# A change to a kernel

A Trainium2 kernel in raw Bass. Each change is traced through the code before it is run; then its result is given, and at the end why.

## The inputs

The reference program's inputs, by name, type and shape:

~~~text
L0_attn_x: float32 [2, 512, 256]
L0_attn_Wqkv: float32 [768, 256]
L0_attn_bqkv: float32 [768]
L0_attn_Wout: float32 [256, 256]
L0_attn_bout: float32 [256]
L0_ffn_router_w: float32 [8, 256]
L0_ffn_w_gate_up: float32 [8, 256, 1024]
L0_ffn_w_down: float32 [8, 512, 256]
L0_ffn_shared_gate_up: float32 [256, 1024]
L0_ffn_shared_down: float32 [512, 256]
~~~

## The kernel

This version passes the check below. Parts that the changes do not touch are left out, as marked.

~~~python
from contextlib import ExitStack
import concourse.bass as bass
from concourse import mybir
ALU = mybir.AluOpType
ACT = mybir.ActivationFunctionType
AX = mybir.AxisListType
F32 = mybir.dt.float32
F32R = mybir.dt.float32r
BF16 = mybir.dt.bfloat16
U32 = mybir.dt.uint32
ENGINE = mybir.EngineType
P = 128
NEG = -1e30
EPS = 1e-5
class Banks:
    def __init__(self, units, turns):
        self.names = [n for n, _ in units]
        self.index = {n: i for i, n in enumerate(self.names)}
        self.who = dict(units)
        self.banks = [banks[i % len(banks)] for count, banks in turns for i in range(count)]
        assert len(self.banks) == len(units)
    def bank(self, name):
        return self.banks[self.index[name]]
    def filled(self, name):
        return self.index[name] + 1
    def emptied(self, name, engine):
        return sum(engine in self.who[n] for n in self.names[: self.index[name] + 1])
    def before(self, name):
        i = self.index[name]
        same = [j for j in range(i) if self.banks[j] == self.banks[i]]
        return self.names[same[-1]] if same else None
def build_block(nc, x, Wqkv, bqkv, Wout, bout, router_w, w_gate_up, w_down, shared_gate_up, shared_down, out):
    NB, S, D = x.shape
    H, HD = 16, 16
    NT = NB * S // P
    TB = S // P
    KC = D // P
    E, _, F2 = w_gate_up.shape
    F = F2 // 2
    FC = F // P
    SLOTS = NT + E - 1
    NG = 4
    SCALE = float(HD) ** -0.5
    assert (D, HD, S, TB, KC, E, F) == (256, 16, 512, 4, 2, 8, 512)
    ctx = ExitStack()
    with ctx:
        def sem(name):
            return ctx.enter_context(nc.semaphore(name))
        BASE = 16544
        KB = 1024
        def at(name, shape, dt, offset):
            return nc.alloc_sbuf_tensor_at(name, shape, dt, offset=BASE + offset)
        ROW = 2 * D + 1
        row_sb = at("row_sb", [P, NT, ROW], F32, -32)
        x_sb = row_sb[:, :, 0:D]
# ... lines 56 to 103 left out
        def little(name, shape, dt, size):
            t = at(name, shape, dt, small[0])
            n = size
            for k in shape[1:]:
                n *= k
            small[0] += (n + 31) // 32 * 32
            return t
        ident = little("ident", [P, P], F32, 4)
        ident_b = little("ident_b", [P, P], BF16, 2)
        mask = little("mask", [P, P], BF16, 2)
        mT_hi = little("mT_hi", [16, P], F32R, 4)
        mT_lo = little("mT_lo", [16, P], F32R, 4)
# ... lines 116 to 154 left out
        ps = ctx.enter_context(nc.psum_tensor("ps", [P, 8, 512], F32))
# ... lines 156 to 159 left out
        xs_dram = nc.dram_tensor("xs_dram", (SLOTS * P, ROW), F32).ap()
        ysh_dram = nc.dram_tensor("ysh_dram", (SLOTS * P, D), F32).ap()
        x_loaded = [sem(f"x_loaded{b}") for b in range(NB)]
        w_loaded = sem("w_loaded")
        bias_loaded = sem("bias_loaded")
        bo_loaded = sem("bo_loaded")
        wgu_loaded = sem("wgu_loaded")
# ... lines 167 to 181 left out
        prep_dve = sem("prep_dve")
        m_filled = sem("m_filled")
        m_reduced = sem("m_reduced")
        mT_filled = sem("mT_filled")
# ... lines 186 to 195 left out
        sh_hi = sem("sh_hi")
        sh_lo = sem("sh_lo")
        post_filled = sem("post_filled")
        post_act = sem("post_act")
        post_dve = sem("post_dve")
        hT_hi_ready = sem("hT_hi_ready")
        hT_lo_ready = sem("hT_lo_ready")
# ... lines 203 to 217 left out
        LAG = 3
        M_BANKS = 11
        def qk_units(b, mts):
            return [(f"QK{b}{mt}", "AD") for mt in mts]
        def v_units(b):
            return [(f"V{b}{i}", "D") for i in range(2)]
        def op_units(b, pairs, alone=False):
            return [u for p in pairs for u in ((f"SQ{b}{p}", "D" if p % 2 and not alone else "A"),
                                               (f"SK{b}{p}", "A" if alone else "AD"))]
        x_units = [[(f"X{b}{kc}", "AD") for kc in range(KC)] for b in range(NB)]
        first_units = [(f"W{i}", "AD") for i in range(3)] + [("WO", "AD"), ("RW", "AD")]
        first_units += x_units[0] + qk_units(0, range(4)) + v_units(0) + x_units[1] + op_units(0, (0, 1))
        n_in_eight = len(first_units)
        first_units += v_units(1)
        mixed_units = [op_units(0, (2, 3), True) + qk_units(1, (0, 2)) + op_units(0, (4, 5), True),
                       op_units(0, (6, 7), True) + qk_units(1, (1, 3)) + op_units(1, (0, 1, 2), True),
                       op_units(1, (3, 4)) + op_units(1, (5, 6, 7), True)]
        assert len(mixed_units) == LAG
        prep_units = first_units + [u for units in mixed_units for u in units]
        prep = Banks(prep_units, [(n_in_eight, range(8)), (len(prep_units) - n_in_eight, (0, 1, 2, 3, 6))])
        LAST_PREP = prep_units[-1][0]
        def mixed(g, i):
            units = mixed_units[g]
            return [name for name, _ in units[len(units) * i // M_BANKS:len(units) * (i + 1) // M_BANKS]]
        def attn_out_units(b):
            return [(f"A{b}{kc}", "AD") for kc in range(KC)] + [(f"OP{b}{i}", "D") for i in range(2)]
        def router_units(b):
            return [(f"X{b}{kc}", "AD") for kc in range(KC)] + [(f"R{b}", "D")]
        def hidden_units(b, fts):
            return [(f"{n}{b}{ft}", who) for ft in fts for n, who in (("G", "A"), ("U", "D"))]
        def down_units(b):
            return [(f"DN{b}{i}", "A") for i in range(2)]
        post_units = attn_out_units(0) + router_units(0)
        n_early = len(post_units)
        post_units += attn_out_units(1)[:2] + hidden_units(0, [0]) + attn_out_units(1)[2:]
        post_units += hidden_units(0, [1, 2, 3]) + down_units(0)[:1] + router_units(1)[:KC]
        post_units += down_units(0)[1:] + router_units(1)[KC:]
        post_units += hidden_units(1, [0])[:1] + [("RK", "D")] + hidden_units(1, [0])[1:]
        post_units += hidden_units(1, [1, 2, 3]) + down_units(1)
        post_units += [("xt0", "AD"), ("g0", "A"), ("u0", "D"), ("xt1", "AD")]
        for s in range(SLOTS):
            if s + 1 < SLOTS:
                post_units += [(f"g{s + 1}", "A")]
            post_units += [(f"ht{s}", "A")]
            if s + 2 < SLOTS:
                post_units += [(f"xt{s + 2}", "AD")]
            if s + 1 < SLOTS:
                post_units += [(f"u{s + 1}", "D")]
            post_units += [(f"dn{s}", "D")]
        post = Banks(post_units, [(n_early, (4, 5)), (len(post_units) - n_early, range(8))])
        GROUPS = NB * NG
        def m_plan():
            return [([0], 3), ([1], 3), ([2], 3), ([3], 3), ([0], 2), ([1], 2), ([2], 2), ([3], 2),
                    ([0, 2], 1), ([1, 3], 1), ([0, 2, 1, 3], 0)]
        def st_plan(u):
            if u < 2:
                return [(2 * u + i, 0, i, 0) for i in range(2)]
            if u < 4:
                return [(2 * (u - 2) + i, kt, i, c) for i in range(2) for kt, c in ((3, 0), (1, P))]
            return [(2 * i + k, 2, i, 256 * k) for i in range(2) for k in range(2)]
        def pt_place(j, kt):
            for u in range(5):
                for j2, kt2, i, c in st_plan(u):
                    if (j2, kt2) == (j, kt):
                        return u, 512 * i + c
        def slot_owners(engine):
            return nc.values_load_multi_w_load_instructions(
                own_u[0:1, 0:SLOTS], engines=(engine,), min_val=0, max_val=E - 1,
                skip_runtime_bounds_check_because="own_u is clamped to 0..E-1 when it is written")[1]
        def owned_half(e, half):
            return wgu_sb[:, bass.ds(e * (KC * F2), KC * F2)].rearrange("p (k n) -> p k n", k=KC)[:, :, F * half:F * half + F]
        MT_ORDER = [2 * (j % 2) + j // 2 for j in range(4)]
        block = ctx.enter_context(nc.Block())
        def row_broadcast(ap, lo, n):
            return bass.AP(tensor=ap.tensor, offset=lo, ap=[[0, P], [1, n]])
        @block.sync
        def _(sp):
            for b in range(NB):
                sp.dma_start(x_sb[:, TB * b:TB * b + TB, :], x[b].rearrange("(t p) d -> p t d", p=P)) \
                    .then_inc(x_loaded[b], 16)
            sp.wait_ge(x_loaded[1], 16)
            sp.wait_ge(w_loaded, 64)
            sp.wait_ge(zero_ready, 1)
            for rows, width in ((xs_dram, ROW), (ysh_dram, D)):
                sp.dma_start(rows.rearrange("(s p) d -> p s d", p=P),
                             zero_sb[:, 0:width].unsqueeze(1).to_broadcast([P, SLOTS, width])).then_inc(slots_zeroed, 16)
            wgu_v = wgu_sb[:, :].rearrange("p (e k n) -> p e k n", e=E, k=KC)
            def load_wgu(experts):
                for e in experts:
                    sp.dma_start(wgu_v[:, e, :, :], w_gate_up[e].rearrange("(k p) n -> p k n", p=P)).then_inc(wgu_loaded, 16)
            for g in range(GROUPS):
                b, gi = divmod(g, NG)
                sp.wait_ge(mT_act, g + 1)
                sp.wait_ge(mT_dve, g + 1)
                for par in range(2):
                    for row, src in ((48, mT_hi), (49, mT_lo)):
                        r = 64 * par + row
                        dst = q_op[b][r:r + 1, 2 * gi:2 * gi + 2, :].bitcast(F32)
                        sp.dma_start(dst.rearrange("o j (t k) -> o (j t) k", k=P),
                                     src[8 * par:8 * par + 8, :].bitcast(F32)).then_inc(max_placed, 16)
                if g == LAG - 1:
                    sp.wait_ge(prep_filled, len(prep_units))
                    sp.wait_ge(prep_dve, prep.emptied(LAST_PREP, "D"))
                    sp.wait_ge(prep_act, prep.emptied(LAST_PREP, "A"))
                if LAG - 1 <= g < LAG + 2:
                    load_wgu((2 * (g - LAG + 1), 2 * (g - LAG + 1) + 1))
                if g == 5:
                    sp.wait_ge(st_filled, 5 * NG)
                    sp.dma_start(sgu_raw[:, :, :], shared_gate_up.rearrange("(k p) n -> p k n", p=P)).then_inc(shared_loaded, 16)
                    sp.dma_start(sdn_raw[:, :, :], shared_down.rearrange("(k p) n -> p k n", p=P)).then_inc(shared_loaded, 16)
                    load_wgu((E - 1,))
                    sp.dma_start(bo_bc[:, :], row_broadcast(bout, 0, D)).then_inc(bo_loaded, 16)
            sp.wait_ge(st_filled, 5 * GROUPS)
            wdn_v = wdn_sb[:, :].rearrange("p (e k n) -> p e k n", e=E, k=FC)
            for e in range(E):
                sp.dma_start(wdn_v[:, e, :, :], w_down[e].rearrange("(k p) n -> p k n", p=P)).then_inc(wdn_loaded, 16)
            sp.wait_ge(post_filled, post.filled("U03"))
            load_wgu((E - 2,))
            sp.wait_ge(scattered, 16 * NT)
            def load_rows(s):
                if s >= 5:
                    sp.wait_ge(final_ready, s - 4)
                sp.dma_start(xin[:, s % 5, :], xs_dram[s * P:s * P + P, :]).then_inc(xin_loaded[s % 5], 16)
            def load_shared(s):
                if s >= 2:
                    sp.wait_ge(post_dve, post.emptied(f"dn{s - 2}", "D"))
                sp.dma_start(ysh_in[:, s % 2, :], ysh_dram[s * P:s * P + P, :]).then_inc(ysh_loaded[s % 2], 16)
            for s in range(5):
                load_rows(s)
            sp.wait_ge(ysh_scattered, 16 * NT)
            for s in range(2):
                load_shared(s)
# ... lines 350 to 355 left out
        def _(pool):
            steps = 0
            def step(ins):
                nonlocal steps
                steps += 1
                ins.then_inc(pool_step, 1)
# ... lines 362 to 370 left out
            def rstd_of(tiles):
                nonlocal norms
                norms += 1
                pool.wait_ge(var_ready, norms)
                pool.tensor_tensor(rstd[:, tiles], var_e[:, tiles], mhalf[:, tiles], ALU.pow).then_inc(rstd_ready, 1)
            rstd_of(slice(0, TB))
            pool.iota(left_sb, [[-P, NT]], base=NT * P, channel_multiplier=-1,
                      allow_small_or_imprecise_dtypes=True).then_inc(consts_ready, 1)
            step(pool.memset(sel[:, :, :, :].bitcast(F32), 0.0))
            step(pool.memset(mask[:, :], 0.0))
            step(pool.memset(ident_b[:, :], 0.0))
            step(pool.memset(k_rows[:, :], 1.0))
            step(pool.memset(v_sb[:, :, :, 16:32], 1.0))
            pool.wait_ge(pool_step, steps)
            sel_v = sel[:, :, :, :].rearrange("p m h (r x) -> p m (h r) x", r=2)
            for m, part in ((0, 0), (0, 2), (1, 1), (2, 0), (2, 1), (3, 2)):
                view = sel_v[:, m, :, 16 * part:16 * part + 16]
                step(pool.affine_select(out=view, in_=view.bitcast(F32), compare_op=ALU.not_equal, fill=1.0,
                                        base=0, pattern=[[-16, 8], [-1, 16]], channel_multiplier=1))
            step(pool.affine_select(out=ident_b[:, :], in_=ident_b[:, :], compare_op=ALU.not_equal, fill=1.0,
                                    base=0, pattern=[[-1, P]], channel_multiplier=1))
            step(pool.affine_select(out=mask[:, :], in_=mask[:, :], compare_op=ALU.is_ge, fill=NEG,
                                    base=0, pattern=[[-1, P]], channel_multiplier=1))
            step(pool.affine_select(out=k_rows[:, 0:1], in_=k_rows[:, 0:1], compare_op=ALU.is_ge, fill=0.0,
# ... lines 395 to 425 left out
            step(pool.memset(ones_e[:, :], 1.0))
            step(pool.iota(desc[:, :], [[-1, E]], base=E, channel_multiplier=0, allow_small_or_imprecise_dtypes=True))
            step(pool.iota(thr[:, :], [[P, E]], base=0, channel_multiplier=0, allow_small_or_imprecise_dtypes=True))
            step(pool.iota(slot_no[:, :], [[1, 16]], base=0, channel_multiplier=0, allow_small_or_imprecise_dtypes=True))
            pool.wait_ge(pool_step, steps)
            pool.affine_select(out=lt_b[:, :], in_=lt_b[:, :], compare_op=ALU.is_gt, fill=0.0, base=0,
# ... lines 432 to 437 left out
                pool.wait_ge(gated_ready, t + 1)
                pool.indirect_dma_start(xs_dram, bass.IndirectOffsetOnAxis(pos_u[:, t:t + 1], 0),
                                        row_sb[:, t, :], None).then_inc(scattered, 16)
            pool.wait_ge(xin_loaded[1], 16)
            for t in range(NT):
                pool.wait_ge(post_act, post.emptied(f"DN{t // TB}{t % TB // 2}", "A"))
                pool.indirect_dma_start(ysh_dram, bass.IndirectOffsetOnAxis(pos_u[:, t:t + 1], 0),
                                        ysh_sb[:, t, :], None).then_inc(ysh_scattered, 16)
            out_rows = out.rearrange("b s d -> (b s) d")
            for s in range(SLOTS):
                i, y, rows = s % NT, ysl[:, s % 4, :], xin[:, s % 5, :]
                pool.wait_ge(xin_loaded[s % 5], 16 * (s // 5 + 1))
                step(pool.tensor_scalar(dest_u[:, s:s + 1], rows[:, 2 * D:ROW], -1.0, float(NT * P), ALU.mult, ALU.add))
                rstd_of(slice(i, i + 1))
                pool.wait_ge(last_norm_ready, s + 1)
                pool.tensor_tensor(y, y, rows[:, 0:D], ALU.add).then_inc(final_ready, 1)
                pool.wait_ge(final_ready, s + 1)
                pool.indirect_dma_start(out_rows, bass.IndirectOffsetOnAxis(dest_u[:, s:s + 1], 0), ysl[:, s % 4, :], None,
                                        bounds_check=NT * P - 1, oob_is_err=False).then_inc(out_scattered[s % 4], 16)
            for i in range(4):
                pool.wait_ge(out_scattered[i], 16 * ((SLOTS - i + 3) // 4))
        @block.scalar
        def _(act):
            act.dma_start(wqkv_raw[:, :, :], Wqkv.rearrange("(r p) d -> p r d", p=P)).then_inc(w_loaded, 16)
            act.dma_start(wout_raw[:, :, :], Wout.rearrange("(r p) d -> p r d", p=P)).then_inc(w_loaded, 16)
            act.dma_start(rw_sb[0:E, :], router_w).then_inc(w_loaded, 16)
            act.dma_start(bqk_raw[0:4, :], bqkv[0:2 * D].rearrange("(m p) -> m p", p=P)).then_inc(w_loaded, 16)
            act.dma_start(bv_bc[:, :], row_broadcast(bqkv, 2 * D, D)).then_inc(bias_loaded, 16)
            def prep_unit(name, out_ap, in_ap, **kw):
                act.wait_ge(prep_filled, prep.filled(name))
                act.activation(out_ap, in_ap, ACT.Identity if kw else ACT.Copy, **kw).then_inc(prep_act, 1)
            wT_f = wT_hi[:, :, :].rearrange("p k n -> p (k n)")
            for i in range(3):
                prep_unit(f"W{i}", wT_f[:, 512 * i:512 * i + 512], ps[:, prep.bank(f"W{i}"), :])
            prep_unit("WO", woT_hi[:, :, :].rearrange("p k n -> p (k n)"), ps[:, prep.bank("WO"), :])
            act.wait_ge(prep_filled, prep.filled("RW"))
            act.activation(bqk[:, :], ps[:, prep.bank("RW"), KC * E:KC * E + 4], ACT.Copy).then_inc(bias_loaded, 1)
            prep_unit("RW", rwT[:, :, 0, :], ps[:, prep.bank("RW"), 0:KC * E].rearrange("p (k e) -> p k e", k=KC))
            act.wait_ge(bias_loaded, 17)
            def prepare(name):
                kind, b, i = name[:-2], int(name[-2]), int(name[-1])
                bank = ps[:, prep.bank(name), :]
                if kind == "X":
                    prep_unit(name, tT_hi[:, i, S * b:S * b + S], bank)
                if kind == "QK":
                    prep_unit(name, qk_hi[:, i, :], bank, bias=bqk[:, i:i + 1])
                if kind == "SQ" and prep.who[name] == "A":
                    prep_unit(name, q_op[b][:, i, :], bank)
                if kind == "SK":
                    act.wait_ge(prep_filled, prep.filled(name))
                    if prep.who[name] == "A":
                        act.activation(k_op[b][1][:, i, :], bank, ACT.Identity, bias=k_ones[:, 1:2], scale=k_rows[:, 1:2])
                    prep_unit(name, k_op[b][0][:, i, :], bank, bias=k_ones[:, 0:1], scale=k_rows[:, 0:1])
            for name, _ in first_units[5:]:
                if name == "SQ00":
                    act.wait_ge(consts_ready, 3)
                prepare(name)
            def exps(g, u):
                n = 5 * g + u
                act.wait_ge(st_filled, n + 1)
                if n == 0:
                    act.wait_ge(slots_zeroed, 32)
                if g >= 1:
                    act.wait_ge(pv_done, 4 * (g - 1) + (1, 1, 3, 3, 4)[u])
                act.activation(pT[:, u, :], st_ps[n % 2].rearrange("p i c -> p (i c)"), ACT.Exp, scale=SCALE) \
                    .then_inc(exp_done, 1)
            def oT_copy(g):
                act.wait_ge(pv_done, 4 * g + 4)
                if g >= 2:
                    act.wait_ge(o_filled, g - 1)
                act.activation(oT_sb[:, g % 2, :], o_ps, ACT.Copy).then_inc(oT_copied, 1)
            def max_hi(g):
                act.wait_ge(mT_filled, g + 1)
                if g >= 1:
                    act.wait_ge(max_placed, 64 * g)
                act.activation(mT_hi[:, :], t_ps[0:16, 0:P], ACT.Copy, scale=-1.0).then_inc(mT_act, 1)
            def shared_hi(cs):
                for c in cs:
                    act.wait_ge(shared_loaded, 32)
                    if c < 4:
                        k, half = divmod(c, 2)
                        o, r = (w[:, k, 512 * half:512 * half + 512] for w in (sgu_hi, sgu_raw))
                    else:
                        o, r = (w[:, 2 * (c - 4):2 * (c - 4) + 2, :] for w in (sdn_hi, sdn_raw))
                    act.activation(o, r, ACT.Copy).then_inc(sh_hi, 1)
            def post_unit(name, out_ap, in_ap, func=ACT.Copy):
                act.wait_ge(post_filled, post.filled(name))
                return act.activation(out_ap, in_ap, func).then_inc(post_act, 1)
            def transposed_hi(b, name):
                for kc in range(KC):
                    post_unit(f"{name}{b}{kc}", rowT_hi[b][:, kc, :], ps[:, post.bank(f"{name}{b}{kc}"), :])
# ... lines 529 to 553 left out
            def shared_hidden(b, ft):
                post_unit(f"G{b}{ft}", silu_sb[:, ft % 2, :], ps[:, post.bank(f"G{b}{ft}"), :], ACT.Silu)
            def shared_hidden_hi(b, ft):
                act.wait_ge(post_dve, post.emptied(f"U{b}{ft}", "D"))
                if b == 1:
                    act.wait_ge(post_filled, post.filled("DN01"))
                act.activation(hT_hi[:, ft, :], h_sb[:, ft % 2, :], ACT.Copy).then_inc(hT_hi_ready, 1)
            def shared_units(b, fts):
                for ft in fts:
                    if b or ft >= 2:
                        bb, ff = (b, ft - 2) if ft >= 2 else (b - 1, ft + 2)
                        act.wait_ge(post_dve, post.emptied(f"U{bb}{ff}", "D"))
                    shared_hidden(b, ft)
                    if ft >= 1:
                        shared_hidden_hi(b, ft - 1)
                    if ft == FC - 1:
                        shared_hidden_hi(b, ft)
            def shared_down(b, i):
                name = f"DN{b}{i}"
                post_unit(name, ysh_sb[:, TB * b + 2 * i:TB * b + 2 * i + 2, :].rearrange("p t d -> p (t d)"),
                          ps[:, post.bank(name), :])
            def apply_norm(dst, src, tiles, n):
                act.wait_ge(shift_ready, n)
                for t in tiles:
                    act.activation(dst[:, t, :], src[:, t, :], ACT.Identity, bias=shift[:, t:t + 1], scale=rstd[:, t:t + 1]) \
                        .then_inc(act_normed, 1)
# ... lines 580 to 582 left out
            shared_units(0, [3])
            apply_norm(tok_sb, x_sb, range(TB + 2, 2 * TB), 2)
            shared_down(0, 0)
            transposed_hi(1, "X")
# ... lines 587 to 590 left out
            def slot_xT(s):
                if s >= 2:
                    act.wait_ge(post_filled, post.filled(f"u{s - 2}"))
                post_unit(f"xt{s}", xinT_hi[:, s % 2, :, :].rearrange("p k t -> p (k t)"),
                          ps[:, post.bank(f"xt{s}"), 0:KC * P])
            def slot_silu(s):
                if s >= 2:
                    act.wait_ge(post_dve, post.emptied(f"u{s - 2}", "D"))
                else:
                    act.wait_ge(post_dve, post.emptied(f"U1{FC - 2 + s}", "D"))
                post_unit(f"g{s}", silu_sb[:, s % 2, :], ps[:, post.bank(f"g{s}"), :], ACT.Silu)
            def slot_weights(s, e, half):
                act.wait_ge(post_filled, post.filled(f"{'gu'[half]}{s - 2}" if s >= 2 else f"U1{FC - 1}"))
                act.activation(wsl_hi[s % 2][:, :, F * half:F * half + F], owned_half(e, half), ACT.Copy) \
                    .then_inc(wsl_hi_ready, 1)
            def slot_hT(s):
                if s >= 2:
                    act.wait_ge(post_filled, post.filled(f"dn{s - 2}"))
                post_unit(f"ht{s}", rhT[:, s % 2, :, :].rearrange("p k t -> p (k t)"), ps[:, post.bank(f"ht{s}"), :])
# ... lines 610 to 633 left out
        def _(dve):
            steps = 0
            def step(ins):
                nonlocal steps
                steps += 1
                return ins.then_inc(dve_step, 1)
            def settle():
                dve.wait_ge(dve_step, steps)
            norms = 0
            def norm_stats(src, tiles):
                nonlocal norms
                for t in tiles:
                    step(dve.bn_stats(stats[:, t, :], src[:, t, :]))
                settle()
                for t in tiles:
                    step(dve.bn_aggr(mv[:, t, :], stats[:, t, :]))
                settle()
                lo, hi = tiles[0], tiles[-1] + 1
                dve.tensor_scalar(var_e[:, lo:hi], mv[:, lo:hi, 1], EPS, None, ALU.add).then_inc(var_ready, 1)
                norms += 1
            def norm_apply(dst, src, t):
                return dve.tensor_scalar(dst[:, t, :], src[:, t, :], mv[:, t, 0:1], rstd[:, t:t + 1],
                                         ALU.subtract, ALU.mult)
            def batch_tiles(b):
                return list(range(TB * b, TB * b + TB))
            def prep_lo(name, out_ap, hi_ap, n=512):
                dve.wait_ge(prep_act, prep.emptied(name, "A"))
                dve.tensor_tensor(out_ap, ps[:, prep.bank(name), 0:n], hi_ap, ALU.subtract).then_inc(prep_dve, 1)
            def first_norm(b):
                dve.wait_ge(x_loaded[b], 16)
                norm_stats(x_sb, batch_tiles(b))
                dve.wait_ge(rstd_ready, norms)
                for t in batch_tiles(b):
                    norm_apply(tok_sb, x_sb, t).then_inc(norm_ready, 1)
            first_norm(0)
            wT_fh = wT_hi[:, :, :].rearrange("p k n -> p (k n)").bitcast(F32)
# ... lines 670 to 709 left out
            def maxima(g, banks):
                for i in banks:
                    heads, qt = m_plan()[i]
                    n = M_BANKS * g + i
                    w = P * (qt + 1)
                    dve.wait_ge(m_filled, n + 1)
                    if g >= 2:
                        dve.wait_ge(mT_filled, g - 1)
                    c = 4 * MT_ORDER[heads[0]] + qt
                    dve.tensor_reduce(rmax[:, g % 2, c:c + 4 * (len(heads) - 1) + 1:4],
                                      m_ps[n % 2][:, 0:w * len(heads)].rearrange("p (h c) -> p h c", c=w),
                                      AX.X, ALU.max).then_inc(m_reduced, 1)
            def max_lo(g):
                dve.wait_ge(mT_act, g + 1)
                dve.scalar_tensor_tensor(out=mT_lo[:, :], in0=t_ps[0:16, 0:P], scalar=-1.0,
                                         in1=mT_hi[:, :].bitcast(F32), op0=ALU.mult, op1=ALU.subtract) \
                    .then_inc(mT_dve, 1)
            def normalise(g):
                b, gi = divmod(g, NG)
                dve.wait_ge(o_filled, g + 1)
                blocks = t_ps.rearrange("p (q j c) -> p q j c", q=TB, j=4)
                settle()
                step(dve.reciprocal(orec[:, :].rearrange("p (q j) -> p q j", j=4), blocks[:, :, :, HD]))
                settle()
                dst = tok_sb[:, TB * b:TB * b + TB, 64 * gi:64 * gi + 64].rearrange("p q (j d) -> p q j d", d=HD)
                dve.tensor_tensor(dst, blocks[:, :, :, 0:HD],
                                  orec[:, :].rearrange("p (q j) -> p q j", j=4).unsqueeze(3).to_broadcast([P, TB, 4, HD]),
                                  ALU.mult).then_inc(o_normed, 1)
            def transposed_lo(b, name):
                for kc in range(KC):
                    unit = f"{name}{b}{kc}"
                    dve.wait_ge(post_act, post.emptied(unit, "A"))
                    dve.tensor_tensor(rowT_lo[b][:, kc, :], ps[:, post.bank(unit), :],
                                      rowT_hi[b][:, kc, :].bitcast(F32), ALU.subtract).then_inc(post_dve, 1)
            def projected(b):
                dve.wait_ge(bo_loaded, 16)
                for i in range(2):
                    name = f"OP{b}{i}"
                    t = TB * b + 2 * i
                    dve.wait_ge(post_filled, post.filled(name))
                    dve.tensor_tensor(tok_sb[:, t:t + 2, :], ps[:, post.bank(name), :].rearrange("p (t d) -> p t d", t=2),
                                      bo_bc[:, :].unsqueeze(1).to_broadcast([P, 2, D]), ALU.add).then_inc(post_dve, 1)
                dve.wait_ge(post_dve, post.emptied(f"OP{b}1", "D"))
                norm_stats(tok_sb, batch_tiles(b))
            def residual(b):
                dve.wait_ge(rstd_ready, norms)
                for t in batch_tiles(b):
                    step(norm_apply(tok_sb, tok_sb, t))
                settle()
                for t in batch_tiles(b):
                    step(dve.tensor_tensor(x_sb[:, t, :], x_sb[:, t, :], tok_sb[:, t, :], ALU.add))
                settle()
                norm_stats(x_sb, batch_tiles(b))
            def second_norm(b, tiles):
                dve.wait_ge(rstd_ready, norms)
                for t in tiles:
                    norm_apply(tok_sb, x_sb, t).then_inc(norm_ready, 1)
            def norm_shift(tiles):
                lo, hi = tiles[0], tiles[-1] + 1
                dve.wait_ge(rstd_ready, norms)
                dve.scalar_tensor_tensor(out=shift[:, lo:hi], in0=mv[:, lo:hi, 0], scalar=-1.0, in1=rstd[:, lo:hi],
                                         op0=ALU.mult, op1=ALU.mult).then_inc(shift_ready, 1)
            def residual_shared(b):
                for i, t in enumerate(batch_tiles(b)):
                    dve.wait_ge(act_normed, i + 1)
                    step(dve.tensor_tensor(x_sb[:, t, :], x_sb[:, t, :], tok_sb[:, t, :], ALU.add))
                settle()
                norm_stats(x_sb, batch_tiles(b))
            def take_logits(b):
                name = f"R{b}"
                dve.wait_ge(post_filled, post.filled(name))
                dve.tensor_reduce(logits[:, TB * b:TB * b + TB, :],
                                  ps[:, post.bank(name), 0:2 * TB * E].rearrange("p (t h e) -> p t e h", h=2, e=E),
                                  AX.X, ALU.add).then_inc(post_dve, 1)
            def shared_lo(n):
                for c in n:
                    dve.wait_ge(sh_hi, c + 1)
                    if c < 4:
                        k, half = divmod(c, 2)
                        o, r, h = (w[:, k, 512 * half:512 * half + 512] for w in (sgu_lo, sgu_raw, sgu_hi))
                    else:
                        o, r, h = (w[:, 2 * (c - 4):2 * (c - 4) + 2, :] for w in (sdn_lo, sdn_raw, sdn_hi))
                    dve.tensor_tensor(o, r, h.bitcast(F32), ALU.subtract).then_inc(sh_lo, 1)
            for s in range(LAG):
                for i in range(M_BANKS):
# ... lines 795 to 823 left out
            def shared_hidden(b, ft):
                name = f"U{b}{ft}"
                dve.wait_ge(post_filled, post.filled(name))
                dve.wait_ge(post_act, post.emptied(f"G{b}{ft}", "A"))
                if ft >= 2 or b:
                    dve.wait_ge(hT_hi_ready, FC * b + ft - 1)
                    dve.wait_ge(hT_lo_ready, FC * b + ft - 1)
                dve.tensor_tensor(h_sb[:, ft % 2, :], ps[:, post.bank(name), :], silu_sb[:, ft % 2, :], ALU.mult) \
                    .then_inc(post_dve, 1)
            def shared_hidden_lo(b, ft):
                dve.wait_ge(hT_hi_ready, FC * b + ft + 1)
                dve.tensor_tensor(hT_lo[:, ft, :], h_sb[:, ft % 2, :], hT_hi[:, ft, :].bitcast(F32), ALU.subtract) \
                    .then_inc(hT_lo_ready, 1)
            def routing():
                e_bc = [P, NT, E]
                dve.wait_ge(post_dve, post.emptied("R1", "D"))
                dve.wait_ge(rconsts_ready, 1)
                dve.tensor_reduce(top[:, :], logits[:, :, :], AX.X, ALU.max).then_inc(top_ready, 1)
                dve.wait_ge(top_ready, 1)
                step(dve.tensor_tensor(hit[:, :, :], logits[:, :, :], top[:, :].unsqueeze(2).to_broadcast(e_bc), ALU.is_equal))
                settle()
                step(dve.tensor_tensor(hit[:, :, :], hit[:, :, :], desc[:, :].unsqueeze(1).to_broadcast(e_bc), ALU.mult))
                settle()
                step(dve.tensor_reduce(first[:, :], hit[:, :, :], AX.X, ALU.max))
                settle()
                step(dve.tensor_tensor(onehot[:, :, :], hit[:, :, :], first[:, :].unsqueeze(2).to_broadcast(e_bc), ALU.is_equal))
                settle()
                dve.tensor_copy(onehot_b[:, :, :], onehot[:, :, :]).then_inc(onehot_ready, 1)
            def slots():
# ... lines 853 to 855 left out
                counts = bank[:, NT * E:NT * E + E]
                step(dve.tensor_tensor(over[:, :, :], counts.unsqueeze(2).to_broadcast([P, E, E]),
                                       thr[:, :].unsqueeze(1).to_broadcast([P, E, E]), ALU.is_gt))
                settle()
                step(dve.tensor_reduce(n_tiles[:, :], over[:, :, :], AX.X, ALU.add))
# ... lines 861 to 864 left out
                settle()
                dve.scalar_tensor_tensor(out=where[:, :, :], in0=base_t[:, :].unsqueeze(1).to_broadcast([P, NT, E]),
                                         scalar=float(P), in1=ranks, op0=ALU.mult, op1=ALU.add).then_inc(post_dve, 1)
                dve.wait_ge(post_dve, post.emptied("RK", "D"))
                step(dve.tensor_tensor(where[:, :, :], where[:, :, :], onehot[:, :, :], ALU.mult))
                settle()
                step(dve.tensor_reduce(pos_f[:, :], where[:, :, :], AX.X, ALU.add))
                settle()
                dve.tensor_copy(pos_u[:, :], pos_f[:, :]).then_inc(pos_ready, 1)
                step(dve.tensor_tensor(past[:, :, :], ends[:, :].unsqueeze(1).to_broadcast([P, 16, E]),
                                       slot_no[:, :].unsqueeze(2).to_broadcast([P, 16, E]), ALU.is_le))
                settle()
                step(dve.tensor_reduce(own_f[:, :], past[:, :, :], AX.X, ALU.add))
                settle()
                dve.tensor_scalar(own_u[:, :], own_f[:, :], float(E - 1), None, ALU.min).then_inc(owner_ready, 1)
            def gated():
                dve.wait_ge(gate_ready, 1)
                for t in range(NT):
                    dve.tensor_scalar(tok_sb[:, t, :], tok_sb[:, t, :], gate[:, t:t + 1], None, ALU.mult) \
                        .then_inc(gated_ready, 1)
            def shared_units(b, fts):
                for ft in fts:
                    shared_hidden(b, ft)
                    if ft >= 1:
                        shared_hidden_lo(b, ft - 1)
                    if ft == FC - 1:
                        shared_hidden_lo(b, ft)
            take_logits(0)
            transposed_lo(1, "A")
            shared_units(0, [0])
            projected(1)
            shared_units(0, [1])
            norm_shift(batch_tiles(1))
            shared_units(0, [2])
            residual_shared(1)
            shared_units(0, [3])
            norm_shift(batch_tiles(1)[2:])
            second_norm(1, batch_tiles(1)[:2])
            transposed_lo(1, "X")
            take_logits(1)
            routing()
            gated()
            slots()
            shared_units(1, [0])
            shared_units(1, [1, 2, 3])
            def slot_mul(s):
                name = f"u{s}"
                dve.wait_ge(post_filled, post.filled(name))
                dve.wait_ge(post_act, post.emptied(f"g{s}", "A"))
                if s >= 2:
                    dve.wait_ge(post_filled, post.filled(f"ht{s - 2}"))
                else:
                    dve.wait_ge(hT_lo_ready, NB * FC)
                dve.tensor_tensor(h_sb[:, s % 2, :], ps[:, post.bank(name), :], silu_sb[:, s % 2, :], ALU.mult) \
                    .then_inc(post_dve, 1)
            def take_output(s):
                i, y = s % NT, ysl[:, s % 4, :]
                if s == 0:
                    dve.wait_ge(scattered, 16 * NT)
                if s >= 4:
                    dve.wait_ge(out_scattered[s % 4], 16 * (s // 4))
                dve.wait_ge(ysh_loaded[s % 2], 16 * (s // 2 + 1))
                dve.wait_ge(post_filled, post.filled(f"dn{s}"))
                dve.tensor_tensor(y, ps[:, post.bank(f"dn{s}"), 0:D], ysh_in[:, s % 2, :], ALU.add).then_inc(post_dve, 1)
                dve.wait_ge(post_dve, post.emptied(f"dn{s}", "D"))
                step(dve.bn_stats(stats[:, i, :], y))
                settle()
# ... lines 932 to 934 left out
            def last_norm(s):
                i, y = s % NT, ysl[:, s % 4, :]
                dve.wait_ge(rstd_ready, norms + s + 1)
                dve.tensor_scalar(y, y, mv[:, i, 0:1], rstd[:, i:i + 1], ALU.subtract, ALU.mult).then_inc(last_norm_ready, 1)
            def slot_xT_lo(s):
                if s >= 2:
                    dve.wait_ge(post_filled, post.filled(f"u{s - 2}"))
                name = f"xt{s}"
                dve.wait_ge(post_act, post.emptied(name, "A"))
                dve.tensor_tensor(xinT_lo[:, s % 2, :, :].rearrange("p k t -> p (k t)"), ps[:, post.bank(name), 0:KC * P],
                                  xinT_hi[:, s % 2, :, :].rearrange("p k t -> p (k t)").bitcast(F32), ALU.subtract) \
                    .then_inc(post_dve, 1)
            def slot_weights_lo(s, e, half):
                cols = slice(F * half, F * half + F)
                dve.wait_ge(wsl_hi_ready, 2 * s + half + 1)
                dve.tensor_tensor(wsl_lo[s % 2][:, :, cols], owned_half(e, half),
                                  wsl_hi[s % 2][:, :, cols].bitcast(F32), ALU.subtract).then_inc(wsl_lo_ready, 1)
# ... lines 952 to 978 left out
        def _(pe):
            def mm(o, lhsT, rhs, start, stop):
                return pe.matmul(o, lhsT, rhs, start=start, stop=stop)
            def split_mm(o, pairs, start=True, stop=True):
                n, total = 0, 3 * len(pairs)
                for (a_hi, a_lo), (b_hi, b_lo) in pairs:
                    for a, c in ((a_hi, b_hi), (a_hi, b_lo), (a_lo, b_hi)):
                        last = mm(o, a, c, start and n == 0, stop and n == total - 1)
                        n += 1
                return last
            def enter_prep(name):
                prev = prep.before(name)
                if prev:
                    for engine, s in (("A", prep_act), ("D", prep_dve)):
                        if engine in prep.who[prev]:
                            pe.wait_ge(s, prep.emptied(prev, engine))
                return ps[:, prep.bank(name), :]
# ... lines 996 to 1013 left out
            def hl(hi, lo, *index):
                return hi[index], lo[index]
            every = slice(None)
            def prepare(name):
# ... lines 1018 to 1036 left out
                if kind in ("SQ", "SK"):
                    m = 0 if kind == "SQ" else 2
                    mt = m + i // 4
                    bank = enter_prep(name)
                    pe.wait_ge(consts_ready, 3)
                    pe.wait_ge(prep_dve, prep.emptied(f"QK{b}{mt}", "D"))
                    mm(bank, sel[:, m, i % 4, :], qk_hi[:, mt, :], True, False)
                    last = mm(bank, sel[:, m + 1, i % 4, :], qk_lo[:, mt, :], False, True)
                last.then_inc(prep_filled, 1)
            for name, _ in first_units[5:]:
                prepare(name)
            def prepared(name):
                pe.wait_ge(prep_act, prep.emptied(name, "A"))
                pe.wait_ge(prep_dve, prep.emptied(name, "D"))
            def m_scores(g, banks):
                b, gi = divmod(g, NG)
                if banks[0] == 0:
                    prepared(f"SK{b}{2 * gi + 1}")
                for i in banks:
                    heads, qt = m_plan()[i]
                    n = M_BANKS * g + i
                    if n >= 2:
                        pe.wait_ge(m_reduced, n - 1)
                    w = P * (qt + 1)
                    for k, j in enumerate(heads):
                        pair = 2 * gi + j // 2
                        mm(m_ps[n % 2][:, w * k:w * k + w], q_op[b][:, pair, qt * P:qt * P + P],
                           k_op[b][j % 2][:, pair, 0:w], k == 0, False)
                    diagonal = m_ps[n % 2][:, 0:w * len(heads)].rearrange("p (h c) -> p h c", c=w)[:, :, w - P:w]
                    mm(diagonal, ident_b[:, :], mask[:, :].unsqueeze(1).to_broadcast([P, len(heads), P]), False, True).then_inc(m_filled, 1)
            def max_transpose(g):
                pe.wait_ge(m_reduced, M_BANKS * (g + 1))
                if g >= LAG + 1:
                    pe.wait_ge(o_normed, g - LAG)
                pe.transpose(t_ps[0:16, 0:P], rmax[:, g % 2, :], ident[:, :]).then_inc(mT_filled, 1)
            def st_scores(g, u):
                b, gi = divmod(g, NG)
                n = 5 * g + u
                if u == 0:
                    pe.wait_ge(max_placed, 64 * (g + 1))
                if n == 0:
                    prepared(LAST_PREP)
                if n >= 2:
                    pe.wait_ge(exp_done, n - 1)
                opened = set()
                plan = st_plan(u)
                for k, (j, kt, i, c) in enumerate(plan):
                    pair = 2 * gi + j // 2
                    w = S - kt * P
                    closes = all(i2 != i for _, _, i2, _ in plan[k + 1:])
                    last = mm(st_ps[n % 2][:, i, c:c + w], k_op[b][j % 2][:, pair, kt * P:kt * P + P],
                              q_op[b][:, pair, kt * P:S], i not in opened, closes)
                    opened.add(i)
                last.then_inc(st_filled, 1)
            def pv(g, kt, units):
                b, gi = divmod(g, NG)
                pe.wait_ge(causal_done, 5 * g + units)
                if kt == 0 and g >= 1:
                    pe.wait_ge(oT_copied, g)
                for j in range(4):
                    u, c = pt_place(j, kt)
                    w = S - kt * P
                    last = pe.matmul(o_ps[32 * j:32 * j + 32, kt * P:S], v_sb[:, TB * b + kt, 4 * gi + j, :],
                                     pT[:, u, c:c + w], start=kt == 0, stop=kt == 2, tile_position=(0, 32 * j))
                last.then_inc(pv_done, 1)
            def o_transposes(g):
                pe.wait_ge(oT_copied, g + 1)
                pe.wait_ge(mT_dve, min(g + LAG + 1, GROUPS))
                if g >= 1:
                    pe.wait_ge(o_normed, g)
                for qt in range(TB):
                    last = pe.transpose(t_ps[:, P * qt:P * qt + P], oT_sb[:, g % 2, P * qt:P * qt + P], ident[:, :])
                last.then_inc(o_filled, 1)
            def enter_post(name):
                prev = post.before(name)
                if prev:
                    for engine, s in (("A", post_act), ("D", post_dve)):
                        if engine in post.who[prev]:
                            pe.wait_ge(s, post.emptied(prev, engine))
                return ps[:, post.bank(name), :]
            def transposed(b, name):
                for kc in range(KC):
                    bank = enter_post(f"{name}{b}{kc}")
                    for i in range(TB):
                        last = pe.transpose(bank[:, P * i:P * i + P], tok_sb[:, TB * b + i, kc * P:kc * P + P], ident[:, :])
                    last.then_inc(post_filled, 1)
            def out_projection(b):
                for i in range(2):
                    bank = enter_post(f"OP{b}{i}")
                    pe.wait_ge(post_dve, post.emptied(f"A{b}1", "D"))
                    for n in range(2):
                        c = P * (2 * i + n)
                        last = split_mm(bank[:, D * n:D * n + D],
                                        [(hl(rowT_hi[b], rowT_lo[b], every, kc, slice(c, c + P)),
                                          hl(woT_hi, woT_lo, every, kc, every)) for kc in range(KC)])
                    last.then_inc(post_filled, 1)
            def router(b):
                bank = enter_post(f"R{b}")
                pe.wait_ge(post_dve, post.emptied(f"X{b}1", "D"))
                for i in range(TB):
                    for kc in range(KC):
                        toks = slice(i * P, i * P + P)
                        mm(bank[:, 2 * E * i:2 * E * i + 2 * E], rowT_hi[b][:, kc, toks],
                           rwT[:, kc, :, :].rearrange("p h e -> p (h e)"), kc == 0, False)
                        last = mm(bank[:, 2 * E * i:2 * E * i + E], rowT_lo[b][:, kc, toks], rwT[:, kc, 0, :],
                                  False, kc == KC - 1)
                last.then_inc(post_filled, 1)
            for s in range(LAG):
# ... lines 1145 to 1150 left out
            for s in range(LAG, GROUPS + LAG + 1):
# ... lines 1152 to 1190 left out
                if s == GROUPS + 2:
                    pe.wait_ge(norm_ready, TB * NB + TB)
                    transposed(0, "X")
                if on_m:
                    m_scores(m, (9, 10))
            def ranks():
                bank = enter_post("RK")
                pe.wait_ge(onehot_ready, 1)
                oh = onehot_b[:, :, :].rearrange("p t e -> p (t e)")
                mm(bank[:, 0:NT * E], lt_b[:, :], oh, True, False)
                for k in range(1, NT):
                    mm(bank[:, E * k:NT * E], ones_b[:, :], oh[:, 0:(NT - k) * E], False, False)
                for k in range(NT):
                    last = mm(bank[:, NT * E:NT * E + E], ones_b[:, :], oh[:, E * k:E * k + E], False, k == NT - 1)
                last.then_inc(post_filled, 1)
            def hidden_half(b, ft, n):
                c = F * n + ft * P
                split_mm(enter_post(f"{'GU'[n]}{b}{ft}"),
                         [(hl(sgu_hi, sgu_lo, every, kc, slice(c, c + P)), hl(rowT_hi[b], rowT_lo[b], every, kc, every))
                          for kc in range(KC)]).then_inc(post_filled, 1)
            def hidden(b, fts):
                for ft in fts:
                    hidden_half(b, ft, 0)
                    hidden_half(b, ft, 1)
            def down(b, i):
                bank = enter_post(f"DN{b}{i}")
                for ft in range(FC):
                    pe.wait_ge(hT_lo_ready, FC * b + ft + 1)
                    for n in range(2):
                        c = P * (2 * i + n)
                        last = split_mm(bank[:, D * n:D * n + D], [(hl(hT_hi, hT_lo, every, ft, slice(c, c + P)),
                                                                    hl(sdn_hi, sdn_lo, every, ft, every))],
                                        ft == 0 and n == 0, ft == FC - 1 and n == 1)
                last.then_inc(post_filled, 1)
            pe.wait_ge(exp_done, 5 * GROUPS)
            router(0)
            pe.wait_ge(sh_lo, 6)
            pe.wait_ge(o_normed, GROUPS)
            transposed(1, "A")
            hidden(0, [0])
            out_projection(1)
            hidden(0, [1, 2, 3])
            down(0, 0)
            pe.wait_ge(norm_ready, 2 * TB * NB - 2)
            pe.wait_ge(act_normed, TB + 2)
            transposed(1, "X")
            down(0, 1)
            router(1)
            hidden_half(1, 0, 0)
            ranks()
            hidden_half(1, 0, 1)
            hidden(1, [1, 2, 3])
            down(1, 0)
            down(1, 1)
            pe.wait_ge(owner_ready, 1)
            pe.wait_ge(wgu_loaded, 16 * E)
            pe.wait_ge(wdn_loaded, 16 * E)
            def slot_xT(s):
                bank = enter_post(f"xt{s}")
                pe.wait_ge(xin_loaded[s % 5], 16 * (s // 5 + 1))
                for kc in range(KC):
                    last = pe.transpose(bank[:, P * kc:P * kc + P], xin[:, s % 5, D + kc * P:D + kc * P + P], ident[:, :])
                last.then_inc(post_filled, 1)
            def slot_half(s, half):
                name = f"{'gu'[half]}{s}"
                bank = enter_post(name)
                pe.wait_ge(post_dve, post.emptied(f"xt{s}", "D"))
                pe.wait_ge(wsl_lo_ready, 2 * s + half + 1)
                split_mm(bank, [(hl(xinT_hi, xinT_lo, every, s % 2, kc, every),
                                 hl(wsl_hi[s % 2], wsl_lo[s % 2], every, kc, slice(F * half, F * half + F)))
                                for kc in range(KC)]).then_inc(post_filled, 1)
            def slot_hT(s):
                bank = enter_post(f"ht{s}")
                pe.wait_ge(post_dve, post.emptied(f"u{s}", "D"))
                for k in range(FC):
                    last = pe.transpose(bank[:, P * k:P * k + P], h_sb[:, s % 2, P * k:P * k + P], ident[:, :])
                last.then_inc(post_filled, 1)
            def slot_down(s, e):
                bank = enter_post(f"dn{s}")
                pe.wait_ge(post_act, post.emptied(f"ht{s}", "A"))
                for k in range(FC):
                    last = mm(bank[:, 0:D], rhT[:, s % 2, k, :],
                              wdn_sb[:, bass.ds(e * (FC * D) + k * D, D)], k == 0, k == FC - 1)
                last.then_inc(post_filled, 1)
# ... lines 1275 to 1288 left out
INPUTS = ["L0_attn_x", "L0_attn_Wqkv", "L0_attn_bqkv", "L0_attn_Wout", "L0_attn_bout", "L0_ffn_router_w",
          "L0_ffn_w_gate_up", "L0_ffn_w_down", "L0_ffn_shared_gate_up", "L0_ffn_shared_down"]
def kernel(**inputs):
    import numpy as np
    import concourse.bacc as bacc
    from concourse.bass_utils import run_bass_kernel_spmd
    nc = bacc.Bacc("TRN2", target_bir_lowering=False, num_devices=1)
    arrays, args = {}, []
    for name in INPUTS:
        a = np.ascontiguousarray(inputs[name])
        arrays[name] = a
        args.append(nc.dram_tensor(name, a.shape, mybir.dt.from_np(a.dtype), kind="ExternalInput").ap())
    out = nc.dram_tensor("out", inputs["L0_attn_x"].shape, F32, kind="ExternalOutput").ap()
# ... lines 1302 to 1305 left out
~~~

## The check

Each version is built for the chip and then run in the instruction-level simulator with its race detector on. The run must end, and the outputs must be finite and agree with the reference within bounds. A version can fail by a data race, a semaphore race, a deadlock, NaN or inf, wrong values, a read of memory that it has not written, or a refusal by the build. The simulator fills memory that was never written with NaN and refuses most reads of bytes that still belong to an earlier tile.

## Change 1, to the kernel above

~~~diff
--- before.py
+++ after.py
@@ -247,10 +247,10 @@
             return [(f"{n}{b}{ft}", who) for ft in fts for n, who in (("G", "A"), ("U", "D"))]
         def down_units(b):
             return [(f"DN{b}{i}", "A") for i in range(2)]
-        post_units = attn_out_units(0) + router_units(0)
+        post_units = attn_out_units(0) + router_units(0)[:KC]
         n_early = len(post_units)
         post_units += attn_out_units(1)[:2] + hidden_units(0, [0]) + attn_out_units(1)[2:]
-        post_units += hidden_units(0, [1, 2, 3]) + down_units(0)[:1] + router_units(1)[:KC]
+        post_units += hidden_units(0, [1, 2, 3]) + down_units(0)[:1] + router_units(0)[KC:] + router_units(1)[:KC]
         post_units += down_units(0)[1:] + router_units(1)[KC:]
         post_units += hidden_units(1, [0])[:1] + [("RK", "D")] + hidden_units(1, [0])[1:]
         post_units += hidden_units(1, [1, 2, 3]) + down_units(1)
@@ -292,9 +292,7 @@
             return bass.AP(tensor=ap.tensor, offset=lo, ap=[[0, P], [1, n]])
         @block.sync
         def _(sp):
-            for b in range(NB):
-                sp.dma_start(x_sb[:, TB * b:TB * b + TB, :], x[b].rearrange("(t p) d -> p t d", p=P)) \
-                    .then_inc(x_loaded[b], 16)
+            sp.dma_start(x_sb[:, 0:TB, :], x[0].rearrange("(t p) d -> p t d", p=P)).then_inc(x_loaded[0], 16)
             sp.wait_ge(x_loaded[1], 16)
             sp.wait_ge(w_loaded, 64)
             sp.wait_ge(zero_ready, 1)
@@ -462,6 +460,7 @@
             act.dma_start(wout_raw[:, :, :], Wout.rearrange("(r p) d -> p r d", p=P)).then_inc(w_loaded, 16)
             act.dma_start(rw_sb[0:E, :], router_w).then_inc(w_loaded, 16)
             act.dma_start(bqk_raw[0:4, :], bqkv[0:2 * D].rearrange("(m p) -> m p", p=P)).then_inc(w_loaded, 16)
+            act.dma_start(x_sb[:, TB:2 * TB, :], x[1].rearrange("(t p) d -> p t d", p=P)).then_inc(x_loaded[1], 16)
             act.dma_start(bv_bc[:, :], row_broadcast(bqkv, 2 * D, D)).then_inc(bias_loaded, 16)
             def prep_unit(name, out_ap, in_ap, **kw):
                 act.wait_ge(prep_filled, prep.filled(name))
@@ -889,7 +888,6 @@
                         shared_hidden_lo(b, ft - 1)
                     if ft == FC - 1:
                         shared_hidden_lo(b, ft)
-            take_logits(0)
             transposed_lo(1, "A")
             shared_units(0, [0])
             projected(1)
@@ -900,6 +898,7 @@
             shared_units(0, [3])
             norm_shift(batch_tiles(1)[2:])
             second_norm(1, batch_tiles(1)[:2])
+            take_logits(0)
             transposed_lo(1, "X")
             take_logits(1)
             routing()
@@ -1223,14 +1222,15 @@
                                         ft == 0 and n == 0, ft == FC - 1 and n == 1)
                 last.then_inc(post_filled, 1)
             pe.wait_ge(exp_done, 5 * GROUPS)
-            router(0)
-            pe.wait_ge(sh_lo, 6)
             pe.wait_ge(o_normed, GROUPS)
             transposed(1, "A")
+            pe.wait_ge(sh_lo, 6)
+            pe.wait_ge(post_dve, post.emptied(f"X0{KC - 1}", "D"))
             hidden(0, [0])
             out_projection(1)
             hidden(0, [1, 2, 3])
             down(0, 0)
+            router(0)
             pe.wait_ge(norm_ready, 2 * TB * NB - 2)
             pe.wait_ge(act_normed, TB + 2)
             transposed(1, "X")
~~~

### Trace

1. Hunks in order.
 - Unit tables: `R0` moves from before `A10` to between `DN00` and `X10`, so `n_early` goes from 7 to 6.
 - SP: only `x[0]` is loaded here.
 - ACT: the `x[1]` load, into tiles 4 to 7 of `x_sb`, on `x_loaded[1]`, goes before `bv_bc`.
 - DVE: `take_logits(0)` moves from before `transposed_lo(1, "A")` to after `second_norm`.
 - PE: `router(0)` moves to after `down(0, 0)`, `sh_lo` 6 goes after `transposed(1, "A")`, and a `post_dve` wait for `X01` is added.

2. Banks. Early units: A00 4, A01 5, OP00 4, OP01 5, X00 4, X01 5. Then A10 0, A11 1, G00 2, U00 3, OP10 4, OP11 5, G01 6, U01 7, G02 0, U02 1, G03 2, U03 3, DN00 4, R0 5, X10 6, X11 7, DN01 0, R1 1, G10 2, RK 3, U10 4, G11 5. `enter_post("R0")` waits for OP11's "D" release, and G11 waits for R0's "D" release. Bank reuse is covered.

3. Do the engines issue units in table order, as the counts require? PE: A10, A11, G00, U00, OP10, OP11, G01 to U03, DN00, R0, X10, X11, DN01, R1; equal to the table. DVE: A10, A11, U00, OP10, OP11, U01, U02, U03, R0, X10, X11, R1; equal. R0 has no "A", so `post_act` counts are unchanged. The counts agree.

4. Can the new order deadlock? `take_logits(0)` needs R0, which PE fills before its waits `norm_ready` 14 and `act_normed` 6. DVE raises `norm_ready` in `second_norm` before `take_logits(0)`. No cycle appears in the printed lines.

5. `hidden(0, [0])` reads `rowT_hi[0]` and `rowT_lo[0]`. `router(0)` used to wait for `X01` ahead of it; the added `pe.wait_ge(post_dve, post.emptied(f"X0{KC - 1}", "D"))` is 6 (A00, A01, OP00, OP01, X00, X01), and the low half itself waits for ACT's high half. That closes the removed wait.

6. The `x[1]` load: `x_loaded[1]` still gets one increment of 16, and `first_norm(b)` and SP wait for it. The destination tiles are disjoint from those of `x[0]`. HWDGE from ACT is legal for a plain fp32 copy. `x_sb` has no earlier writer in the printed lines. Nothing breaks here.

7. Moving `sh_lo` 6 behind `transposed(1, "A")`: the transposes read `tok_sb` and `ident`, guarded by `o_normed`, and `hidden(0, [0])`, first printed reader of `sgu_hi`/`sgu_lo` here, remains behind the wait. ACT's `rowT_hi[1]` copy no longer gets its ordering after `shared_lo` from this wait; whether those bytes overlap `sgu_raw` or `sdn_raw` is in left-out lines 56 to 103. That stays undecided.

8. `router(0)` now reads `rowT_hi[0]` and `rowT_lo[0]` after U03 and DN00. Who may write those bytes by then? Later printed activity includes SP: `sp.wait_ge(post_filled, post.filled("U03"))` followed by `load_wgu((E - 2,))`. This holds back expert 6's slice of `wgu_sb` until U03's matmuls are done, so that slice shares memory with something U03 is last to read.

9. Which operand? U03 reads `sgu_hi`/`sgu_lo` and `rowT_hi[0]`/`rowT_lo[0]`. The shared weights are needed again by `hidden(1, ...)`, so U03 cannot release them. `rowT[0]` has no reader after U03 in the old order: `router(0)` and `hidden(0, ...)` were the last. Sizes fit: expert 6 is KC * F2 * 4 = 2 * 1024 * 4 = 8192 bytes per partition; `rowT_hi[0]` plus `rowT_lo[0]` is 2 * (2 * 512 * 4) = 8192. The allocation line is left out, but the printed wait and sizes point to this overlap.

10. Run it by hand. U03 is unit index 17, so SP passes at `post_filled` 18. DN00 makes 19 and R0 makes 20. Once 18 is reached, SP issues the expert 6 DMA while PE performs DN00 and then the router's matmuls on `rowT[0]`. No later wait on SP before the load covers R0, and PE waits for `wgu_loaded` only after `down(1, 1)`. The Trainium skill's architecture overview states that engines run in parallel and synchronise only through semaphores. Write and reads are therefore unordered.

11. Weighing: PSUM order, counts and the moved x load close. The expert 6 DMA against `router(0)`'s reads of `rowT[0]` is a race on any schedule in the detector's sense; wrong logits would only follow from it. The step 7 overlap is a weaker second candidate, of the same kind. The forecast is a data race, with the unseen layout as the remaining doubt.

Verdict before the run: it fails with a data race (chance of passing: 9 in 100).

### Result

The version failed with a data race.

~~~text
RaceCondition: Single-core race (core 0)
READ(rowT_hi0_52) without proper synchronization with prior op WRITE(wgu_sb_90) that updates wgu_loaded to 128, but this READ only waited on wgu_loaded >= 112. The prior op is SDMA packets on HWDGE queue of SP (qSPDynamicHW) engines 0,1,2,3,4,5,6,7,8,9,10,11,12,13,14,15 (#53 on engine 0).
Prior Instruction I-224 :  SP DMACopy wait:S[post_filled]>=18 out=[dt.float32@wgu_sb_90_set+12288:[[16384, 128], [1024, 2], [1, 1024]]] in=[dt.float32@L0_ffn_w_gate_up_set+1572864:[[1024, 128], [131072, 2], [1, 1024]]] queue=qSPDynamicHW mode=Copy oob_is_err=True cce_op=AluOpType.bypass single_packet=False ant_dge_precooked=True  update:S[wgu_loaded]+=16
Current Instruction I-3862 :  PE Matmult wait:S[post_dve]>=6 out=[dt.float32@ps_set+2560:[[4096, 128], [1, 16]]] in=[dt.float32r@rwT_116_set:[[32, 128], [1, 16]], dt.float32r@rowT_hi0_52_set:[[1024, 128], [1, 128]]] start_tensor_calc=True stop_tensor_calc=False tile_size=(128, 128) tile_position=(0, 0) 
~~~

## Trying a fix

Steps 8 to 10 hold: I-224 is the expert 6 load, passing at `post_filled` 18; I-3862 is `router(0)` in bank 5, reading `rowT_hi[0]`. `wgu_loaded` reaches 128 only with that load. SP must wait for `R0`, 20, which also covers `U03`; the moved router stays.

~~~diff
--- before.py
+++ after.py
@@ -330,5 +330,5 @@
             for e in range(E):
                 sp.dma_start(wdn_v[:, e, :, :], w_down[e].rearrange("(k p) n -> p k n", p=P)).then_inc(wdn_loaded, 16)
-            sp.wait_ge(post_filled, post.filled("U03"))
+            sp.wait_ge(post_filled, post.filled("R0"))
             load_wgu((E - 2,))
             sp.wait_ge(scattered, 16 * NT)
~~~

PE raises 20 at the last matmul of `router(0)`, after every read of `rowT[0]`, so the expert 6 write follows them all. `router(0)` waits for nothing from this SP load, and PE needs `wgu_loaded` 128 only after `down(1, 1)`, so no cycle appears. A race on the step 7 overlap would probably have been reported earlier in the run. Left-out waits or layout overlaps after the router remain the risk. Chance of passing: 88 in 100.

The patched version passed the check.

The pass confirms that waiting for `R0` cures the race; the patched version was not run on a chip. It gives up the overlap of the expert 6 load with `down(0, 0)` and `router(0)`. What SP issues after that load waits for `scattered`, which already comes after `take_logits(0)`. "SP must wait for `R0`" is too strong: issuing `router(0)` before U03 on PE, its table entry and `take_logits(0)` moved to match, would bring it under the old count.

## Why change 1 failed

A wait on a count frees bytes only when every reader of them comes at or before that count. The Trainium skill's TensorE page has matmuls complete in program order. Before the change R0 was fill 7 and U03 fill 19, so SP's wait for U03 covered the router's reads too.

A chip is exposed as well: the skill's overview calls unsynchronised concurrent access to the same memory a real hazard. Wrong logits are possible there; no version was run on a chip.

The trace in hindsight. The forecast was right, and steps 8 to 10 decided it.

Step 9's overlap was inferred from sizes and a printed wait, the allocation being left out; the message confirms it for `rowT_hi0` and does not name `rowT_lo`. Step 10's "PE waits for `wgu_loaded` only after `down(1, 1)`" fits the printed lines; the message's bound of 112, which is seven loads of 16, comes from no printed PE wait on `wgu_loaded` itself and stays unexplained.

Step 7's doubt is settled as far as this check goes: the patched version keeps `pe.wait_ge(sh_lo, 6)` behind `transposed(1, "A")`, and no race was reported. Whether those bytes overlap is still not shown.

To carry over. When a reader of a buffer moves later on its engine, look for waits elsewhere that free the same bytes on the count of the former last reader, here `post.filled("U03")`, and check that the count still covers the moved reader.
